# A change to a kernel

A Trainium2 kernel in Tile for eight cores. Each change is traced through the code before it is run; then its result is given, and at the end why.

## The inputs

From the reference program:

~~~python
kernel_name = 'mk_hybrid_d1_jaxref_r8_3efc69'
~~~

The reference program's inputs, by name, type and shape, before any split over the cores:

~~~text
L0_attn_a_x: bfloat16 [16, 256, 128]
L0_attn_a_Wq: bfloat16 [128, 128]
L0_attn_a_bq: bfloat16 [128]
L0_attn_a_Wk: bfloat16 [128, 128]
L0_attn_a_bk: bfloat16 [128]
L0_attn_a_Wv: bfloat16 [128, 128]
L0_attn_a_bv: bfloat16 [128]
L0_attn_a_Wo: bfloat16 [128, 128]
L0_attn_a_bo: bfloat16 [128]
L0_attn_a_nrope_freq: bfloat16 [1]
L0_attn_b_attn_w: bfloat16 [384, 128]
L0_attn_b_attn_b: bfloat16 [384]
L0_attn_b_out_w: bfloat16 [128, 128]
L0_attn_b_out_b: bfloat16 [128]
L0_ffn_w1_w: bfloat16 [512, 128]
L0_ffn_w1_s: bfloat16 [512]
L0_ffn_w2_w: bfloat16 [512, 128]
L0_ffn_w2_s: bfloat16 [512]
L0_ffn_h1_w: bfloat16 [512, 512]
L0_ffn_h1_s: bfloat16 [512]
L0_ffn_h2_w: bfloat16 [512, 512]
L0_ffn_h2_s: bfloat16 [512]
L0_ffn_w3_w: bfloat16 [128, 512]
L0_ffn_w3_s: bfloat16 [128]
~~~

## The kernel

This version passes the check below.

~~~python
import contextlib
import math
import numpy as np
import concourse.bass as bass
import concourse.tile as tile
from concourse import mybir
F32 = mybir.dt.float32
BF = mybir.dt.bfloat16
ACTF = mybir.ActivationFunctionType
ALU = mybir.AluOpType
PI = math.pi
EPS = 1e-5
BASE_FREQ = 10000.0
MIN_L = 1.0 - 17 / 100.0
SDT_L = (BASE_FREQ - MIN_L * BASE_FREQ) * 2.0
ROPE_SCALE = 2.0 * PI / 255.0
SET_EXP = "natural_log_exp_and_others"
SET_SILU = "silu_and_others"
SET_GELU = "gelu_and_others"
def input_shard_spec():
    return {"L0_attn_a_x": (("core_a", "core_b", "hbm"), None, None)}
def _consts():
    p = np.arange(128)
    d = p % 64
    spatial = d >= 32
    j = (d - 32) % 16
    c = np.zeros((128, 8), np.float32)
    c[:, 0] = np.where(spatial, -j / 16.0, 0.0)
    c[:, 1] = np.where(spatial, ROPE_SCALE, 0.0)
    for i in range(4):
        c[:, 3 + i] = (p // 8) % 4 == i
    return c
def kernel(tc: tile.TileContext, ins: dict, outs: list) -> None:
    nc = tc.nc
    out = outs[0][:, :, :]
    PE, ACT, DVE, POOL = nc.tensor, nc.scalar, nc.vector, nc.gpsimd
    g = lambda n: ins["L0_" + n][tuple(slice(None) for _ in ins["L0_" + n].shape)]
    with contextlib.ExitStack() as es:
        cp = es.enter_context(tc.sbuf_pool(name="cp", bufs=1))
        wk = es.enter_context(tc.sbuf_pool(name="wk", bufs=2))
        pp = es.enter_context(tc.psum_pool(name="pp", bufs=8))
        def ps_t(shape, dt=F32):
            return pp.tile(shape, dt, tag="ps", name="ps")
        last_act = [None]
        def chain(bi):
            if last_act[0] is not None:
                tc.add_manual_dep(
                    bi.ins, last_act[0],
                    mybir.DependencyInfo(mybir.DependencyClass.NoSync, mybir.DependencyReason.DATA),
                    reason="activation table order",
                )
            last_act[0] = bi.ins.name
            return bi
        act = lambda *a, **k: chain(ACT.activation(*a, **k))
        table = lambda n: chain(ACT.preload_act_table_set(n))
        table(SET_SILU)
        frq = cp.tile([128, 1], BF, name="frq")
        cst = cp.tile([128, 8], F32, name="cst")
        ctab = nc.inline_tensor(_consts(), name="ctab")
        xin = cp.tile([128, 2, 2, 128], BF, name="xin")
        wa = cp.tile([128, 4, 128], BF, name="wa")
        rows = cp.tile([1, 8, 128], BF, name="rows")
        srow = cp.tile([1, 17, 128], BF, name="srow")
        raw = {}
        for n, ot, idim in [("w1", 4, 128), ("w2", 4, 128), ("h1", 4, 512), ("h2", 4, 512), ("w3", 1, 512)]:
            raw[n] = cp.tile([128, ot, idim], BF, name="raw_" + n)
        rawb = cp.tile([128, 4, 128], BF, name="rawb")
        xv = g("attn_a_x").rearrange("b (p j) e -> b p j e", j=2)
        nc.sync.dma_start(out=xin[:, 0], in_=xv[0])
        nc.sync.dma_start(out=frq[:], in_=g("attn_a_nrope_freq")[:].partition_broadcast(128))
        nc.sync.dma_start(out=cst[:], in_=ctab[:, :])
        nc.sync.dma_start(out=xin[:, 1], in_=xv[1])
        wdma = lambda i, n: nc.sync.dma_start(out=wa[:, i], in_=g("attn_a_" + n)[:, :])
        rdma = lambda i, n: POOL.dma_start(out=rows[:, i], in_=g(n)[:].unsqueeze(0))
        rdma(0, "attn_a_bq")
        rdma(1, "attn_a_bk")
        wdma(0, "Wq")
        wdma(1, "Wk")
        wdma(2, "Wv")
        SC = {"w1": 0, "w2": 4, "h1": 8, "h2": 12, "w3": 16}
        for n in ["w1", "w2", "h1", "h2", "w3"]:
            nt = 1 if n == "w3" else 4
            POOL.dma_start(
                out=srow[:, SC[n] : SC[n] + nt].rearrange("o t p -> o (t p)"), in_=g(f"ffn_{n}_s")[:].unsqueeze(0)
            )
        fdma = lambda n: nc.sync.dma_start(out=raw[n][:], in_=g(f"ffn_{n}_w").rearrange("(t p) i -> p t i", p=128))
        fdma("w1")
        fdma("w2")
        wdma(3, "Wo")
        rdma(2, "attn_a_bv")
        rdma(3, "attn_a_bo")
        fdma("h1")
        fdma("h2")
        fdma("w3")
        aw = g("attn_b_attn_w").rearrange("(h c d) i -> c h d i", c=3, d=8)
        for c in range(3):
            nc.sync.dma_start(out=rawb[:, c], in_=aw[c])
        nc.sync.dma_start(out=rawb[:, 3], in_=g("attn_b_out_w")[:, :])
        ab = g("attn_b_attn_b").rearrange("(o h c d) -> o c h d", o=1, c=3, d=8)
        for c in range(3):
            nc.sync.dma_start(out=rows[:, 5 + c].rearrange("o (h d) -> o h d", d=8), in_=ab[:, c])
        nc.sync.dma_start(out=rows[:, 4], in_=g("attn_b_out_b")[:].unsqueeze(0))
        ident = cp.tile([128, 128], BF, name="ident")
        m01 = cp.tile([128, 128], BF, name="m01")
        ones = cp.tile([128, 256], BF, name="ones")
        bpi = cp.tile([128, 2], F32, name="bpi")
        eps = cp.tile([128, 1], F32, name="eps")
        nhalf = cp.tile([128, 2], F32, name="nhalf")
        wrot = cp.tile([128, 2, 128], BF, name="wrot")
        brot = cp.tile([1, 2, 128], BF, name="brot")
        tio = cp.tile([128, 2, 128], F32, name="tio")
        DVE.memset(ones[:], 1.0)
        DVE.memset(bpi[:, 0:1], -PI / 2)
        DVE.memset(bpi[:, 1:2], -PI / 4)
        DVE.memset(eps[:], EPS)
        DVE.memset(nhalf[:], -0.5)
        DVE.memset(wrot[:], 0.0)
        DVE.memset(brot[:], 0.0)
        POOL.affine_select(ident[:], ones[:, 0:128], pattern=[[1, 128]], compare_op=ALU.is_equal, fill=0.0, base=0, channel_multiplier=-1)
        POOL.iota(tio[:], pattern=[[1, 2], [2, 128]], base=0, channel_multiplier=0, allow_small_or_imprecise_dtypes=True)
        POOL.affine_select(m01[:], ones[:, 0:128], pattern=[[1, 128]], compare_op=ALU.is_ge, fill=0.0, base=0, channel_multiplier=-1)
        def ln_stats(X, first=False):
            st = wk.tile([128, 2, 6], F32, name="st")
            mv = wk.tile([128, 2, 2], F32, name="mv")
            rs = wk.tile([128, 2], F32, name="rs")
            for j in range(2):
                DVE.bn_stats(st[:, j], X[:, j])
            for j in range(2):
                DVE.bn_aggr(mv[:, j], st[:, j])
            if first:
                DVE.tensor_scalar(rs[:], mv[:, :, 1], EPS, None, op0=ALU.add)
                POOL.tensor_tensor(rs[:], rs[:], nhalf[:], op=ALU.pow)
            else:
                act(rs[:], mv[:, :, 1], ACTF.Ln, bias=eps[:])
                act(rs[:], rs[:], ACTF.Exp, scale=-0.5)
            return mv, rs
        def ln_norm(X, mv, rs):
            xn = wk.tile([128, 2, 128], BF, name="xn")
            tp = ps_t([128, 2, 128], BF)
            for j in range(2):
                DVE.tensor_scalar(xn[:, j], X[:, j], mv[:, j, 0:1], rs[:, j : j + 1], op0=ALU.subtract, op1=ALU.mult)
                PE.transpose(tp[:, j], xn[:, j], ident[:])
            return tp
        def ln_evac(tp, natural=False):
            xT = wk.tile([128, 2, 128], BF, name="xT")
            if natural:
                DVE.tensor_copy(xT[:].rearrange("p a b -> p (a b)").rearrange("p (t j) -> p j t", j=2), tp[:])
            else:
                DVE.tensor_copy(xT[:], tp[:])
            return xT[:].rearrange("p a b -> p (a b)")
        sg = cp.tile([128, 4], F32, name="sg")
        s2 = cp.tile([128, 256], F32, name="s2")
        s4 = cp.tile([128, 256], F32, name="s4")
        Ct = cp.tile([128, 256], BF, name="Ct")
        St = cp.tile([128, 256], BF, name="St")
        tv = tio[:].rearrange("p a b -> p (a b)")
        act(sg[:, 0:1], frq[:], ACTF.Tanh, scale=0.5)
        DVE.tensor_scalar(sg[:, 0:1], sg[:, 0:1], 0.5 * SDT_L, 0.5 * SDT_L + MIN_L * BASE_FREQ, op0=ALU.mult, op1=ALU.add)
        POOL.tensor_tensor(sg[:, 1:2], sg[:, 0:1], cst[:, 0:1], op=ALU.pow)
        DVE.tensor_scalar(sg[:, 2:3], sg[:, 1:2], cst[:, 1:2], 0.5, op0=ALU.mult, op1=ALU.mult)
        DVE.tensor_scalar(sg[:, 3:4], sg[:, 1:2], cst[:, 1:2], 0.25, op0=ALU.mult, op1=ALU.mult)
        X0 = [xin[:, b] for b in range(2)]
        lns = [ln_stats(X0[b], True) for b in range(2)]
        act(s2[:], tv, ACTF.Sin, bias=bpi[:, 0:1], scale=sg[:, 2:3])
        act(s4[:], tv, ACTF.Sin, bias=bpi[:, 1:2], scale=sg[:, 3:4])
        c2 = cp.tile([128, 256], F32, name="c2")
        c4 = cp.tile([128, 256], F32, name="c4")
        act(c2[:], s2[:], ACTF.Square)
        act(c4[:], s4[:], ACTF.Square)
        table(SET_EXP)
        lnt = [ln_norm(X0[b], *lns[b]) for b in range(2)]
        def rot(dst, src):
            v = dst.rearrange("p i (h s d) -> p (i h) s d", h=2, s=4)
            s = src.rearrange("p i (h s d) -> p (i h) s d", h=2, s=4)
            POOL.tensor_scalar(v[:, :, 2], s[:, :, 3], -1.0, None, op0=ALU.mult)
            POOL.tensor_copy(v[:, :, 3], s[:, :, 2])
        rot(brot[:], rows[:, 0:2])
        rot(wrot[:], wa[:, 0:2])
        xTa = [ln_evac(lnt[b]) for b in range(2)]
        DVE.tensor_scalar(Ct[:], c2[:], 2.0, -1.0, op0=ALU.mult, op1=ALU.add)
        DVE.tensor_scalar(c4[:], c4[:], 4.0, -2.0, op0=ALU.mult, op1=ALU.add)
        DVE.tensor_tensor(St[:], c4[:], s2[:], op=ALU.mult)
        T = {}
        scol = cp.tile([128, 17], BF, name="scol")
        evs = [0]
        def evac(dst, src):
            evs[0] += 1
            if evs[0] % 2:
                ACT.copy(dst, src)
            else:
                DVE.tensor_copy(dst, src)
        def scale_cols():
            ps = ps_t([128, 17])
            for i in range(17):
                PE.matmul(ps[:, i : i + 1], srow[0:1, i], ones[0:1, 0:1], start=True, stop=True)
            DVE.tensor_copy(scol[:], ps[:])
        def prep(n, ot, itiles):
            dst = T[n] = cp.tile([128, itiles, ot * 128], BF, name="T_" + n)
            dg = cp.tile([128, ot, 128], BF, name="dg_" + n)
            POOL.affine_select(
                dg[:], scol[:, SC[n] : SC[n] + ot].unsqueeze(2).to_broadcast([128, ot, 128]),
                pattern=[[0, ot], [1, 128]], compare_op=ALU.is_equal, fill=0.0, base=0, channel_multiplier=-1,
            )
            for i in range(itiles):
                ps = ps_t([128, ot, 128])
                for o in range(ot):
                    PE.matmul(ps[:, o], raw[n][:, o, i * 128 : (i + 1) * 128], dg[:, o], start=True, stop=True)
                evac(dst[:, i], ps[:].rearrange("p t o -> p (t o)"))
                yield
        Tb = cp.tile([128, 4, 128], BF, name="T_b")
        bo2 = cp.tile([1, 2, 128], BF, name="bo2")
        bcol = cp.tile([128, 8], BF, name="bcol")
        bcf = cp.tile([128, 2], F32, name="bcf")
        def bias_a():
            ps = ps_t([128, 8])
            for i in (2, 3):
                PE.matmul(ps[:, i : i + 1], rows[0:1, i], ones[0:1, 0:1], start=True, stop=True)
            DVE.tensor_copy(bcol[:, 2:4], ps[:, 2:4])
            pr = ps_t([1, 128])
            PE.matmul(pr[:], bcol[:, 2:3], wa[:, 3], start=True, stop=False)
            PE.matmul(pr[:], bcol[:, 3:4], ident[:], start=False, stop=True)
            DVE.tensor_copy(bo2[:, 0], pr[:])
        def prep_b():
            ps = ps_t([128, 4, 128], BF)
            for c in range(4):
                PE.transpose(ps[:, c], rawb[:, c], ident[:])
            DVE.tensor_copy(Tb[:], ps[:])
            yield
            ps = ps_t([128, 8])
            for i in (4, 5, 6, 7):
                PE.matmul(ps[:, i : i + 1], rows[0:1, i], ones[0:1, 0:1], start=True, stop=True)
            DVE.tensor_copy(bcol[:, 4:8], ps[:, 4:8])
            DVE.tensor_copy(bcf[:], ps[:, 5:7])
            pr = ps_t([1, 128])
            PE.matmul(pr[:], bcol[:, 7:8], Tb[:, 3], start=True, stop=False)
            PE.matmul(pr[:], bcol[:, 4:5], ident[:], start=False, stop=True)
            DVE.tensor_copy(bo2[:, 1], pr[:])
            yield
        def prep_all():
            scale_cols()
            yield
            yield from prep("w1", 4, 1)
            yield from prep("w2", 4, 1)
            bias_a()
            yield
            yield from prep("h1", 4, 4)
            yield from prep("h2", 4, 4)
            yield from prep("w3", 1, 4)
            yield from prep_b()
        def out_proj(oT, W, brow, X, natural):
            ps = ps_t([128, 2, 128])
            ov = oT.rearrange("p (t j) -> p j t", j=2) if natural else oT.rearrange("p (j t) -> p j t", j=2)
            for j in range(2):
                PE.matmul(ps[:, j], ov[:, j], W, start=True, stop=False)
                PE.matmul(ps[:, j], ones[0:1, 0:128], brow, start=False, stop=True)
            X1 = wk.tile([128, 2, 128], F32, name="X1", bufs=6)
            DVE.tensor_tensor(X1[:], ps[:], X[:], op=ALU.add)
            return X1
        def attn_a(b, X, xT, res):
            qk = []
            for i in range(2):
                ps = ps_t([128, 2, 256])
                PE.matmul(ps[:, 0], wa[:, i], xT, start=True, stop=False)
                PE.matmul(ps[:, 0], rows[0:1, i], ones[0:1, :], start=False, stop=True)
                PE.matmul(ps[:, 1], wrot[:, i], xT, start=True, stop=False)
                PE.matmul(ps[:, 1], brot[0:1, i], ones[0:1, :], start=False, stop=True)
                t1 = wk.tile([128, 256], BF, name="t1")
                t2 = wk.tile([128, 256], BF, name="t2")
                DVE.tensor_tensor(t1[:], ps[:, 0], Ct[:], op=ALU.mult)
                DVE.tensor_tensor(t2[:], ps[:, 1], St[:], op=ALU.mult)
                r = wk.tile([128, 256], BF, name=f"qk{i}")
                DVE.tensor_tensor(r[:], t1[:], t2[:], op=ALU.add)
                qk.append(r)
                yield
            q, k = qk
            pv = ps_t([128, 2, 2, 64])
            for kt in range(2):
                PE.matmul(pv[:, kt].rearrange("p h d -> p (h d)"), xT[:, kt * 128 : (kt + 1) * 128], wa[:, 2], start=True, stop=True)
            V = wk.tile([128, 2, 2, 65], BF, name="Va")
            POOL.memset(V[:, :, :, 64:65], 1.0)
            ACT.copy(V[:, :, :, 0:64], pv[:])
            P = wk.tile([128, 2, 2, 256], BF, name="Pa")
            for h in range(2):
                sp = ps_t([128, 2, 256])
                sl = slice(64 * h, 64 * h + 64)
                for kt in range(2):
                    PE.matmul(sp[:, kt], k[sl, kt * 128 : (kt + 1) * 128], q[sl, :], start=True, stop=True)
                act(P[:, h], sp[:], ACTF.Exp, scale=0.125)
                yield
            po = ps_t([128, 2, 2, 65])
            for t in range(2):
                for h in range(2):
                    for kt in range(2):
                        PE.matmul(po[:, t, h], P[:, h, kt, t * 128 : (t + 1) * 128], V[:, kt, h], start=kt == 0, stop=kt == 1)
            rc = wk.tile([128, 2, 2, 1], F32, name="rca")
            DVE.reciprocal(rc[:], po[:, :, :, 64:65])
            o = wk.tile([128, 4, 64], BF, name="oa")
            DVE.tensor_tensor(
                o[:], po[:, :, :, 0:64].rearrange("p t h d -> p (t h) d"),
                rc[:].rearrange("p t h o -> p (t h) o").to_broadcast([128, 4, 64]), op=ALU.mult,
            )
            yield
            tp = ps_t([128, 2, 128], BF)
            for t in range(2):
                PE.transpose(tp[:, t], o[:, 2 * t : 2 * t + 2].rearrange("p h d -> p (h d)"), ident[:])
            oT = wk.tile([128, 256], BF, name="oTa")
            DVE.tensor_copy(oT[:], tp[:].rearrange("p t q -> p (t q)"))
            res[b] = out_proj(oT[:], wa[:, 3], bo2[:, 0], X, False)
            yield
        def ffn(b, X, res, last=None):
            mv, rs = ln_stats(X)
            if b == 1:
                table(SET_SILU)
            yield
            tp = ln_norm(X, mv, rs)
            xT = ln_evac(tp)
            yield
            h = wk.tile([128, 4, 256], BF, name="h0")
            s = wk.tile([128, 4, 256], BF, name="s0")
            p1, p2 = [], []
            for hf in range(2):
                for ll, n in ((p1, "w1"), (p2, "w2")):
                    ps = ps_t([128, 2, 256])
                    for oo in range(2):
                        o = 2 * hf + oo
                        PE.matmul(ps[:, oo], T[n][:, 0, o * 128 : (o + 1) * 128], xT, start=True, stop=True)
                    ll.append(ps)
                sl = slice(2 * hf, 2 * hf + 2)
                act(s[:, sl], p1[hf][:], ACTF.Silu)
                DVE.tensor_tensor(h[:, sl], s[:, sl], p2[hf][:], op=ALU.mult)
            if b == 1:
                table(SET_GELU)
            yield
            for n in ("h1", "h2"):
                hn = wk.tile([128, 4, 256], BF, name="h_" + n)
                for hf in range(2):
                    ps = ps_t([128, 2, 256])
                    for oo in range(2):
                        o = 2 * hf + oo
                        for kt in range(4):
                            PE.matmul(ps[:, oo], T[n][:, kt, o * 128 : (o + 1) * 128], h[:, kt], start=kt == 0, stop=kt == 3)
                    act(hn[:, 2 * hf : 2 * hf + 2], ps[:], ACTF.Gelu)
                h = hn
                if n == "h2" and b == 1 and last is None:
                    table(SET_EXP)
                yield
            ps = ps_t([128, 2, 128])
            for j in range(2):
                for kt in range(4):
                    PE.matmul(ps[:, j], h[:, kt, j * 128 : (j + 1) * 128], T["w3"][:, kt], start=kt == 0, stop=kt == 3)
            if last is not None:
                DVE.tensor_tensor(last, ps[:], X[:], op=ALU.add)
            else:
                X1 = wk.tile([128, 2, 128], F32, name="X1", bufs=6)
                DVE.tensor_tensor(X1[:], ps[:], X[:], op=ALU.add)
                res[b] = X1
            yield
        def attn_b(b, X, res):
            mv, rs = ln_stats(X)
            yield
            tp = ln_norm(X, mv, rs)
            xT = ln_evac(tp, True)
            yield
            pq = ps_t([128, 2, 256])
            PE.matmul(pq[:, 0], Tb[:, 0], xT, start=True, stop=True)
            PE.matmul(pq[:, 1], Tb[:, 1], xT, start=True, stop=True)
            q = wk.tile([128, 256], BF, name="qb")
            k = wk.tile([128, 256], BF, name="kb")
            DVE.tensor_scalar(q[:], pq[:, 0], bcf[:, 0:1], None, op0=ALU.add)
            act(k[:], pq[:, 1], ACTF.Identity, bias=bcf[:, 1:2])
            qm = wk.tile([128, 4, 256], BF, name="qm")
            for i in range(4):
                DVE.tensor_scalar(qm[:, i], q[:], cst[:, 3 + i : 4 + i], None, op0=ALU.mult)
            pv = ps_t([128, 2, 128])
            for kt in range(2):
                PE.matmul(pv[:, kt], xT[:, kt * 128 : (kt + 1) * 128], Tb[:, 2], start=True, stop=True)
            V = wk.tile([128, 2, 16, 9], BF, name="Vb")
            POOL.memset(V[:, :, :, 8:9], 1.0)
            DVE.tensor_copy(V[:, :, :, 0:8], pv[:].rearrange("p t (h d) -> p t h d", d=8))
            yield
            P0 = wk.tile([128, 4, 4, 256], BF, name="P0")
            P1 = wk.tile([128, 4, 4, 128], BF, name="P1")
            sc = 1.0 / math.sqrt(8.0)
            mb = lambda n: m01[:].unsqueeze(1).to_broadcast([128, n, 128])
            for j in range(4):
                sl = slice(32 * j, 32 * j + 32)
                for i2 in range(2):
                    ps = ps_t([128, 2, 256])
                    PE.matmul(ps[:], k[sl, 0:128], qm[sl, 2 * i2 : 2 * i2 + 2, :], start=True, stop=True)
                    act(P0[:, j, 2 * i2 : 2 * i2 + 2], ps[:], ACTF.Exp, scale=sc)
                    pv0 = P0[:, j, 2 * i2 : 2 * i2 + 2, 0:128]
                    POOL.affine_select(pv0, pv0, pattern=[[0, 2], [1, 128]], compare_op=ALU.is_ge, fill=0.0, base=0, channel_multiplier=-1)
                    yield
                ps = ps_t([128, 4, 128])
                PE.matmul(ps[:], k[sl, 128:256], qm[sl, :, 128:256], start=True, stop=True)
                act(P1[:, j], ps[:], ACTF.Exp, scale=sc)
                DVE.tensor_tensor(P1[:, j], P1[:, j], mb(4), op=ALU.mult)
                yield
            po = ps_t([128, 2, 16, 9])
            for j in range(4):
                for i in range(4):
                    h = 4 * j + i
                    for t in range(2):
                        PE.matmul(po[:, t, h], P0[:, j, i, t * 128 : (t + 1) * 128], V[:, 0, h], start=True, stop=t == 0)
                        if t == 1:
                            PE.matmul(po[:, t, h], P1[:, j, i], V[:, 1, h], start=False, stop=True)
            rc = wk.tile([128, 2, 16, 1], F32, name="rcb")
            DVE.reciprocal(rc[:], po[:, :, :, 8:9])
            o = wk.tile([128, 2, 16, 8], BF, name="ob")
            DVE.tensor_tensor(
                o[:].rearrange("p t h d -> p (t h) d"),
                po[:, :, :, 0:8].rearrange("p t h d -> p (t h) d"),
                rc[:].rearrange("p t h o -> p (t h) o").to_broadcast([128, 32, 8]),
                op=ALU.mult,
            )
            yield
            tp = ps_t([128, 2, 128], BF)
            for t in range(2):
                PE.transpose(tp[:, t], o[:, t].rearrange("p h d -> p (h d)"), ident[:])
            oT = wk.tile([128, 256], BF, name="oTb")
            DVE.tensor_copy(oT[:], tp[:].rearrange("p t q -> p (t q)"))
            res[b] = out_proj(oT[:], Tb[:, 3], bo2[:, 1], X, True)
            yield
        def run(gens):
            gens = list(gens)
            while gens:
                for q in list(gens):
                    try:
                        next(q)
                    except StopIteration:
                        gens.remove(q)
        y = cp.tile([128, 2, 256], BF, name="y")
        every = cp.tile([128, 2, 8, 256], BF, name="every")
        r1, r2, r3 = [None] * 2, [None] * 2, [None] * 2
        run([attn_a(0, X0[0], xTa[0], r1), attn_a(1, X0[1], xTa[1], r1), prep_all()])
        run([ffn(0, r1[0], r2), ffn(1, r1[1], r2)])
        run([attn_b(0, r2[0], r3), attn_b(1, r2[1], r3)])
        run([ffn(b, r3[b], None, y[:, b].rearrange("p (j e) -> p j e", j=2)) for b in range(2)])
        ov = out.rearrange("(r b) (p j) e -> p b r (j e)", b=2, j=2)
        with tc.collective(replica_groups=[list(range(8))], shared_outs=[every[:]], sems=2) as cc:
            for b in range(2):
                inc = cc.remote_dma_broadcast_einops(every[:, b], y[:, b], remote_sem=cc.sems[b], repeat="R p f -> S p R f")
                cc.wait_inc(cc.sems[b], inc, acquire=[every[:, b]])
        for b in range(2):
            nc.sync.dma_start(out=ov[:, b], in_=every[:, b])
~~~

## The check

Each version is built for the chip and then run in the instruction-level simulator with its race detector on. The run must end, and the outputs must be finite and agree with the reference within bounds. A version can fail by a data race, a semaphore race, a deadlock, NaN or inf, wrong values, a read of memory that it has not written, or a refusal by the build. The simulator fills memory that was never written with NaN and refuses most reads of bytes that still belong to an earlier tile. Tile gives a tile its slot at its first write; tiles of one tag take their slots in the order in which the code first writes them, while other ready work may be reordered; a deadlock over slots is found when the kernel is built.

## Change 1, to the kernel above

~~~diff
--- before.py
+++ after.py
@@ -24,11 +24,9 @@
     d = p % 64
     spatial = d >= 32
     j = (d - 32) % 16
-    c = np.zeros((128, 8), np.float32)
+    c = np.zeros((128, 2), np.float32)
     c[:, 0] = np.where(spatial, -j / 16.0, 0.0)
     c[:, 1] = np.where(spatial, ROPE_SCALE, 0.0)
-    for i in range(4):
-        c[:, 3 + i] = (p // 8) % 4 == i
     return c
 def kernel(tc: tile.TileContext, ins: dict, outs: list) -> None:
     nc = tc.nc
@@ -38,9 +36,12 @@
     with contextlib.ExitStack() as es:
         cp = es.enter_context(tc.sbuf_pool(name="cp", bufs=1))
         wk = es.enter_context(tc.sbuf_pool(name="wk", bufs=2))
-        pp = es.enter_context(tc.psum_pool(name="pp", bufs=8))
+        pp = es.enter_context(tc.psum_pool(name="pp", bufs=6))
+        pw = es.enter_context(tc.psum_pool(name="pw", bufs=2))
         def ps_t(shape, dt=F32):
             return pp.tile(shape, dt, tag="ps", name="ps")
+        def pw_t(shape, dt=F32):
+            return pw.tile(shape, dt, tag="pw", name="pw")
         last_act = [None]
         def chain(bi):
             if last_act[0] is not None:
@@ -54,8 +55,33 @@
         act = lambda *a, **k: chain(ACT.activation(*a, **k))
         table = lambda n: chain(ACT.preload_act_table_set(n))
         table(SET_SILU)
+        ident = cp.tile([128, 128], BF, name="ident")
+        m01 = cp.tile([128, 128], BF, name="m01")
+        ones = cp.tile([128, 512], BF, name="ones")
+        bpi = cp.tile([128, 2], F32, name="bpi")
+        eps = cp.tile([128, 1], F32, name="eps")
+        nhalf = cp.tile([128, 2], F32, name="nhalf")
+        wrot = cp.tile([128, 2, 128], BF, name="wrot")
+        zb = cp.tile([128, 4, 128], BF, name="zb")
+        zo = cp.tile([128, 2, 128], BF, name="zo")
+        zq = cp.tile([128, 5, 128], BF, name="zq")
+        wqm = cp.tile([128, 4, 128], BF, name="wqm")
+        tio = cp.tile([128, 2, 128], F32, name="tio")
+        DVE.memset(ones[:], 1.0)
+        POOL.memset(zb[:], 0.0)
+        POOL.affine_select(ident[:], ones[:, 0:128], pattern=[[1, 128]], compare_op=ALU.is_equal, fill=0.0, base=0, channel_multiplier=-1)
+        DVE.memset(bpi[:, 0:1], -PI / 2)
+        DVE.memset(bpi[:, 1:2], -PI / 4)
+        DVE.memset(eps[:], EPS)
+        DVE.memset(nhalf[:], -0.5)
+        DVE.memset(wrot[:], 0.0)
+        DVE.memset(zo[:], 0.0)
+        POOL.iota(tio[:], pattern=[[1, 2], [2, 128]], base=0, channel_multiplier=0, allow_small_or_imprecise_dtypes=True)
+        warm = ps_t([128, 512])
+        for _ in range(8):
+            PE.matmul(warm[:], ones[:, 0:128], ones[:], start=True, stop=True)
         frq = cp.tile([128, 1], BF, name="frq")
-        cst = cp.tile([128, 8], F32, name="cst")
+        cst = cp.tile([128, 2], F32, name="cst")
         ctab = nc.inline_tensor(_consts(), name="ctab")
         xin = cp.tile([128, 2, 2, 128], BF, name="xin")
         wa = cp.tile([128, 4, 128], BF, name="wa")
@@ -65,61 +91,48 @@
         for n, ot, idim in [("w1", 4, 128), ("w2", 4, 128), ("h1", 4, 512), ("h2", 4, 512), ("w3", 1, 512)]:
             raw[n] = cp.tile([128, ot, idim], BF, name="raw_" + n)
         rawb = cp.tile([128, 4, 128], BF, name="rawb")
+        SC = {"w1": 0, "w2": 4, "h1": 8, "h2": 12, "w3": 16}
+        def sdma(eng, n):
+            nt = 1 if n == "w3" else 4
+            eng.dma_start(
+                out=srow[:, SC[n] : SC[n] + nt].rearrange("o t p -> o (t p)"), in_=g(f"ffn_{n}_s")[:].unsqueeze(0)
+            )
+        fdma = lambda n: nc.sync.dma_start(out=raw[n][:], in_=g(f"ffn_{n}_w").rearrange("(t p) i -> p t i", p=128))
+        wdma = lambda i, n: nc.sync.dma_start(out=wa[:, i], in_=g("attn_a_" + n)[:, :])
+        rdma = lambda dst, n: POOL.dma_start(out=dst, in_=g(n)[:].unsqueeze(0))
         xv = g("attn_a_x").rearrange("b (p j) e -> b p j e", j=2)
         nc.sync.dma_start(out=xin[:, 0], in_=xv[0])
         nc.sync.dma_start(out=frq[:], in_=g("attn_a_nrope_freq")[:].partition_broadcast(128))
         nc.sync.dma_start(out=cst[:], in_=ctab[:, :])
         nc.sync.dma_start(out=xin[:, 1], in_=xv[1])
-        wdma = lambda i, n: nc.sync.dma_start(out=wa[:, i], in_=g("attn_a_" + n)[:, :])
-        rdma = lambda i, n: POOL.dma_start(out=rows[:, i], in_=g(n)[:].unsqueeze(0))
-        rdma(0, "attn_a_bq")
-        rdma(1, "attn_a_bk")
+        rdma(zb[0:1, 0], "attn_a_bq")
+        rdma(zb[0:1, 1], "attn_a_bk")
+        sdma(POOL, "w1")
         wdma(0, "Wq")
         wdma(1, "Wk")
+        sdma(nc.sync, "w2")
+        fdma("w1")
         wdma(2, "Wv")
-        SC = {"w1": 0, "w2": 4, "h1": 8, "h2": 12, "w3": 16}
-        for n in ["w1", "w2", "h1", "h2", "w3"]:
-            nt = 1 if n == "w3" else 4
-            POOL.dma_start(
-                out=srow[:, SC[n] : SC[n] + nt].rearrange("o t p -> o (t p)"), in_=g(f"ffn_{n}_s")[:].unsqueeze(0)
-            )
-        fdma = lambda n: nc.sync.dma_start(out=raw[n][:], in_=g(f"ffn_{n}_w").rearrange("(t p) i -> p t i", p=128))
-        fdma("w1")
         fdma("w2")
+        sdma(nc.sync, "h1")
+        fdma("h1")
         wdma(3, "Wo")
-        rdma(2, "attn_a_bv")
-        rdma(3, "attn_a_bo")
-        fdma("h1")
+        sdma(nc.sync, "h2")
         fdma("h2")
+        sdma(nc.sync, "w3")
         fdma("w3")
-        aw = g("attn_b_attn_w").rearrange("(h c d) i -> c h d i", c=3, d=8)
-        for c in range(3):
-            nc.sync.dma_start(out=rawb[:, c], in_=aw[c])
-        nc.sync.dma_start(out=rawb[:, 3], in_=g("attn_b_out_w")[:, :])
-        ab = g("attn_b_attn_b").rearrange("(o h c d) -> o c h d", o=1, c=3, d=8)
-        for c in range(3):
-            nc.sync.dma_start(out=rows[:, 5 + c].rearrange("o (h d) -> o h d", d=8), in_=ab[:, c])
-        nc.sync.dma_start(out=rows[:, 4], in_=g("attn_b_out_b")[:].unsqueeze(0))
-        ident = cp.tile([128, 128], BF, name="ident")
-        m01 = cp.tile([128, 128], BF, name="m01")
-        ones = cp.tile([128, 256], BF, name="ones")
-        bpi = cp.tile([128, 2], F32, name="bpi")
-        eps = cp.tile([128, 1], F32, name="eps")
-        nhalf = cp.tile([128, 2], F32, name="nhalf")
-        wrot = cp.tile([128, 2, 128], BF, name="wrot")
-        brot = cp.tile([1, 2, 128], BF, name="brot")
-        tio = cp.tile([128, 2, 128], F32, name="tio")
-        DVE.memset(ones[:], 1.0)
-        DVE.memset(bpi[:, 0:1], -PI / 2)
-        DVE.memset(bpi[:, 1:2], -PI / 4)
-        DVE.memset(eps[:], EPS)
-        DVE.memset(nhalf[:], -0.5)
-        DVE.memset(wrot[:], 0.0)
-        DVE.memset(brot[:], 0.0)
-        POOL.affine_select(ident[:], ones[:, 0:128], pattern=[[1, 128]], compare_op=ALU.is_equal, fill=0.0, base=0, channel_multiplier=-1)
-        POOL.iota(tio[:], pattern=[[1, 2], [2, 128]], base=0, channel_multiplier=0, allow_small_or_imprecise_dtypes=True)
-        POOL.affine_select(m01[:], ones[:, 0:128], pattern=[[1, 128]], compare_op=ALU.is_ge, fill=0.0, base=0, channel_multiplier=-1)
-        def ln_stats(X, first=False):
+        def late_loads():
+            rdma(rows[0:1, 2], "attn_a_bv")
+            rdma(rows[0:1, 3], "attn_a_bo")
+            aw = g("attn_b_attn_w").rearrange("(h c d) i -> c h d i", c=3, d=8)
+            for c in range(3):
+                nc.sync.dma_start(out=rawb[:, c], in_=aw[c])
+            nc.sync.dma_start(out=rawb[:, 3], in_=g("attn_b_out_w")[:, :])
+            ab = g("attn_b_attn_b").rearrange("(o h c d) -> o c h d", o=1, c=3, d=8)
+            for c in range(3):
+                nc.sync.dma_start(out=rows[:, 5 + c].rearrange("o (h d) -> o h d", d=8), in_=ab[:, c])
+            nc.sync.dma_start(out=rows[:, 4], in_=g("attn_b_out_b")[:].unsqueeze(0))
+        def ln_stats(X, on_act):
             st = wk.tile([128, 2, 6], F32, name="st")
             mv = wk.tile([128, 2, 2], F32, name="mv")
             rs = wk.tile([128, 2], F32, name="rs")
@@ -127,21 +140,19 @@
                 DVE.bn_stats(st[:, j], X[:, j])
             for j in range(2):
                 DVE.bn_aggr(mv[:, j], st[:, j])
-            if first:
+            if on_act:
+                act(rs[:], mv[:, :, 1], ACTF.Ln, bias=eps[:])
+                act(rs[:], rs[:], ACTF.Exp, scale=-0.5)
+            else:
                 DVE.tensor_scalar(rs[:], mv[:, :, 1], EPS, None, op0=ALU.add)
                 POOL.tensor_tensor(rs[:], rs[:], nhalf[:], op=ALU.pow)
-            else:
-                act(rs[:], mv[:, :, 1], ACTF.Ln, bias=eps[:])
-                act(rs[:], rs[:], ACTF.Exp, scale=-0.5)
             return mv, rs
-        def ln_norm(X, mv, rs):
+        def ln_norm(X, mv, rs, natural=False):
             xn = wk.tile([128, 2, 128], BF, name="xn")
-            tp = ps_t([128, 2, 128], BF)
+            tp = pw_t([128, 2, 128], BF)
             for j in range(2):
                 DVE.tensor_scalar(xn[:, j], X[:, j], mv[:, j, 0:1], rs[:, j : j + 1], op0=ALU.subtract, op1=ALU.mult)
                 PE.transpose(tp[:, j], xn[:, j], ident[:])
-            return tp
-        def ln_evac(tp, natural=False):
             xT = wk.tile([128, 2, 128], BF, name="xT")
             if natural:
                 DVE.tensor_copy(xT[:].rearrange("p a b -> p (a b)").rearrange("p (t j) -> p j t", j=2), tp[:])
@@ -151,32 +162,31 @@
         sg = cp.tile([128, 4], F32, name="sg")
         s2 = cp.tile([128, 256], F32, name="s2")
         s4 = cp.tile([128, 256], F32, name="s4")
+        c2 = cp.tile([128, 256], F32, name="c2")
+        c4 = cp.tile([128, 256], F32, name="c4")
         Ct = cp.tile([128, 256], BF, name="Ct")
         St = cp.tile([128, 256], BF, name="St")
         tv = tio[:].rearrange("p a b -> p (a b)")
+        X0 = [xin[:, b] for b in range(2)]
         act(sg[:, 0:1], frq[:], ACTF.Tanh, scale=0.5)
         DVE.tensor_scalar(sg[:, 0:1], sg[:, 0:1], 0.5 * SDT_L, 0.5 * SDT_L + MIN_L * BASE_FREQ, op0=ALU.mult, op1=ALU.add)
         POOL.tensor_tensor(sg[:, 1:2], sg[:, 0:1], cst[:, 0:1], op=ALU.pow)
         DVE.tensor_scalar(sg[:, 2:3], sg[:, 1:2], cst[:, 1:2], 0.5, op0=ALU.mult, op1=ALU.mult)
         DVE.tensor_scalar(sg[:, 3:4], sg[:, 1:2], cst[:, 1:2], 0.25, op0=ALU.mult, op1=ALU.mult)
-        X0 = [xin[:, b] for b in range(2)]
-        lns = [ln_stats(X0[b], True) for b in range(2)]
         act(s2[:], tv, ACTF.Sin, bias=bpi[:, 0:1], scale=sg[:, 2:3])
         act(s4[:], tv, ACTF.Sin, bias=bpi[:, 1:2], scale=sg[:, 3:4])
-        c2 = cp.tile([128, 256], F32, name="c2")
-        c4 = cp.tile([128, 256], F32, name="c4")
         act(c2[:], s2[:], ACTF.Square)
         act(c4[:], s4[:], ACTF.Square)
         table(SET_EXP)
-        lnt = [ln_norm(X0[b], *lns[b]) for b in range(2)]
-        def rot(dst, src):
+        lns = [ln_stats(X0[b], False) for b in range(2)]
+        def rot(eng, dst, src):
             v = dst.rearrange("p i (h s d) -> p (i h) s d", h=2, s=4)
             s = src.rearrange("p i (h s d) -> p (i h) s d", h=2, s=4)
-            POOL.tensor_scalar(v[:, :, 2], s[:, :, 3], -1.0, None, op0=ALU.mult)
-            POOL.tensor_copy(v[:, :, 3], s[:, :, 2])
-        rot(brot[:], rows[:, 0:2])
-        rot(wrot[:], wa[:, 0:2])
-        xTa = [ln_evac(lnt[b]) for b in range(2)]
+            eng.tensor_scalar(v[:, :, 2], s[:, :, 3], -1.0, None, op0=ALU.mult)
+            eng.tensor_copy(v[:, :, 3], s[:, :, 2])
+        rot(DVE, zb[0:1, 2:4], zb[0:1, 0:2])
+        xTa = [ln_norm(X0[b], *lns[b]) for b in range(2)]
+        rot(DVE, wrot[:], wa[:, 0:2])
         DVE.tensor_scalar(Ct[:], c2[:], 2.0, -1.0, op0=ALU.mult, op1=ALU.add)
         DVE.tensor_scalar(c4[:], c4[:], 4.0, -2.0, op0=ALU.mult, op1=ALU.add)
         DVE.tensor_tensor(St[:], c4[:], s2[:], op=ALU.mult)
@@ -189,11 +199,16 @@
                 ACT.copy(dst, src)
             else:
                 DVE.tensor_copy(dst, src)
-        def scale_cols():
-            ps = ps_t([128, 17])
-            for i in range(17):
+        def scale_cols(ns):
+            ps = pw_t([128, 17])
+            a, z = SC[ns[0]], SC[ns[-1]] + (1 if ns[-1] == "w3" else 4)
+            for i in range(a, z):
                 PE.matmul(ps[:, i : i + 1], srow[0:1, i], ones[0:1, 0:1], start=True, stop=True)
-            DVE.tensor_copy(scol[:], ps[:])
+            if "w2" in ns:
+                DVE.tensor_copy(scol[:, 0:4], ps[:, 0:4])
+                DVE.tensor_scalar(scol[:, 4:8], ps[:, 4:8], 0.5, None, op0=ALU.mult)
+            else:
+                DVE.tensor_copy(scol[:, a:z], ps[:, a:z])
         def prep(n, ot, itiles):
             dst = T[n] = cp.tile([128, itiles, ot * 128], BF, name="T_" + n)
             dg = cp.tile([128, ot, 128], BF, name="dg_" + n)
@@ -201,58 +216,57 @@
                 dg[:], scol[:, SC[n] : SC[n] + ot].unsqueeze(2).to_broadcast([128, ot, 128]),
                 pattern=[[0, ot], [1, 128]], compare_op=ALU.is_equal, fill=0.0, base=0, channel_multiplier=-1,
             )
-            for i in range(itiles):
-                ps = ps_t([128, ot, 128])
-                for o in range(ot):
-                    PE.matmul(ps[:, o], raw[n][:, o, i * 128 : (i + 1) * 128], dg[:, o], start=True, stop=True)
-                evac(dst[:, i], ps[:].rearrange("p t o -> p (t o)"))
-                yield
+            if ot == 4:
+                for i in range(itiles):
+                    ps = pw_t([128, ot, 128])
+                    for o in range(ot):
+                        PE.matmul(ps[:, o], raw[n][:, o, i * 128 : (i + 1) * 128], dg[:, o], start=True, stop=True)
+                    evac(dst[:, i], ps[:].rearrange("p t o -> p (t o)"))
+            else:
+                ps = pw_t([128, itiles, 128])
+                for i in range(itiles):
+                    PE.matmul(ps[:, i], raw[n][:, 0, i * 128 : (i + 1) * 128], dg[:, 0], start=True, stop=True)
+                evac(dst[:], ps[:])
         Tb = cp.tile([128, 4, 128], BF, name="T_b")
-        bo2 = cp.tile([1, 2, 128], BF, name="bo2")
         bcol = cp.tile([128, 8], BF, name="bcol")
-        bcf = cp.tile([128, 2], F32, name="bcf")
         def bias_a():
-            ps = ps_t([128, 8])
+            ps = pw_t([128, 8])
             for i in (2, 3):
                 PE.matmul(ps[:, i : i + 1], rows[0:1, i], ones[0:1, 0:1], start=True, stop=True)
             DVE.tensor_copy(bcol[:, 2:4], ps[:, 2:4])
-            pr = ps_t([1, 128])
+            pr = pw_t([1, 128])
             PE.matmul(pr[:], bcol[:, 2:3], wa[:, 3], start=True, stop=False)
             PE.matmul(pr[:], bcol[:, 3:4], ident[:], start=False, stop=True)
-            DVE.tensor_copy(bo2[:, 0], pr[:])
+            DVE.tensor_copy(zo[0:1, 0], pr[:])
+        def split_heads(dst, src):
+            d = dst.rearrange("p i (g k d) -> p i g k d", k=4, d=8)
+            s = src.rearrange("p (g k d) -> p g k d", k=4, d=8)
+            for i in range(4):
+                POOL.tensor_copy(d[:, i, :, i], s[:, :, i])
         def prep_b():
-            ps = ps_t([128, 4, 128], BF)
+            POOL.memset(wqm[:], 0.0)
+            POOL.memset(zq[:], 0.0)
+            split_heads(zq[0:1, 0:4], rows[0:1, 5])
+            POOL.tensor_copy(zq[0:1, 4], rows[0:1, 6])
+            ps = pw_t([128, 4, 128], BF)
             for c in range(4):
                 PE.transpose(ps[:, c], rawb[:, c], ident[:])
             DVE.tensor_copy(Tb[:], ps[:])
-            yield
-            ps = ps_t([128, 8])
-            for i in (4, 5, 6, 7):
+            split_heads(wqm[:], Tb[:, 0])
+            ps = pw_t([128, 8])
+            for i in (4, 7):
                 PE.matmul(ps[:, i : i + 1], rows[0:1, i], ones[0:1, 0:1], start=True, stop=True)
             DVE.tensor_copy(bcol[:, 4:8], ps[:, 4:8])
-            DVE.tensor_copy(bcf[:], ps[:, 5:7])
-            pr = ps_t([1, 128])
+            pr = pw_t([1, 128])
             PE.matmul(pr[:], bcol[:, 7:8], Tb[:, 3], start=True, stop=False)
             PE.matmul(pr[:], bcol[:, 4:5], ident[:], start=False, stop=True)
-            DVE.tensor_copy(bo2[:, 1], pr[:])
-            yield
-        def prep_all():
-            scale_cols()
-            yield
-            yield from prep("w1", 4, 1)
-            yield from prep("w2", 4, 1)
-            bias_a()
-            yield
-            yield from prep("h1", 4, 4)
-            yield from prep("h2", 4, 4)
-            yield from prep("w3", 1, 4)
-            yield from prep_b()
-        def out_proj(oT, W, brow, X, natural):
-            ps = ps_t([128, 2, 128])
+            DVE.tensor_copy(zo[0:1, 1], pr[:])
+        def out_proj(oT, W, z, X, natural):
+            ps = pw_t([128, 2, 128])
             ov = oT.rearrange("p (t j) -> p j t", j=2) if natural else oT.rearrange("p (j t) -> p j t", j=2)
             for j in range(2):
-                PE.matmul(ps[:, j], ov[:, j], W, start=True, stop=False)
-                PE.matmul(ps[:, j], ones[0:1, 0:128], brow, start=False, stop=True)
+                PE.matmul(ps[:, j], ones[:, 0:128], z, start=True, stop=False)
+                PE.matmul(ps[:, j], ov[:, j], W, start=False, stop=True)
             X1 = wk.tile([128, 2, 128], F32, name="X1", bufs=6)
             DVE.tensor_tensor(X1[:], ps[:], X[:], op=ALU.add)
             return X1
@@ -260,10 +274,9 @@
             qk = []
             for i in range(2):
                 ps = ps_t([128, 2, 256])
-                PE.matmul(ps[:, 0], wa[:, i], xT, start=True, stop=False)
-                PE.matmul(ps[:, 0], rows[0:1, i], ones[0:1, :], start=False, stop=True)
-                PE.matmul(ps[:, 1], wrot[:, i], xT, start=True, stop=False)
-                PE.matmul(ps[:, 1], brot[0:1, i], ones[0:1, :], start=False, stop=True)
+                for r, w in ((0, wa), (1, wrot)):
+                    PE.matmul(ps[:, r], zb[:, 2 * r + i], ones[:, 0:256], start=True, stop=False)
+                    PE.matmul(ps[:, r], w[:, i], xT, start=False, stop=True)
                 t1 = wk.tile([128, 256], BF, name="t1")
                 t2 = wk.tile([128, 256], BF, name="t2")
                 DVE.tensor_tensor(t1[:], ps[:, 0], Ct[:], op=ALU.mult)
@@ -271,7 +284,6 @@
                 r = wk.tile([128, 256], BF, name=f"qk{i}")
                 DVE.tensor_tensor(r[:], t1[:], t2[:], op=ALU.add)
                 qk.append(r)
-                yield
             q, k = qk
             pv = ps_t([128, 2, 2, 64])
             for kt in range(2):
@@ -279,6 +291,7 @@
             V = wk.tile([128, 2, 2, 65], BF, name="Va")
             POOL.memset(V[:, :, :, 64:65], 1.0)
             ACT.copy(V[:, :, :, 0:64], pv[:])
+            yield
             P = wk.tile([128, 2, 2, 256], BF, name="Pa")
             for h in range(2):
                 sp = ps_t([128, 2, 256])
@@ -286,7 +299,7 @@
                 for kt in range(2):
                     PE.matmul(sp[:, kt], k[sl, kt * 128 : (kt + 1) * 128], q[sl, :], start=True, stop=True)
                 act(P[:, h], sp[:], ACTF.Exp, scale=0.125)
-                yield
+            yield
             po = ps_t([128, 2, 2, 65])
             for t in range(2):
                 for h in range(2):
@@ -299,37 +312,32 @@
                 o[:], po[:, :, :, 0:64].rearrange("p t h d -> p (t h) d"),
                 rc[:].rearrange("p t h o -> p (t h) o").to_broadcast([128, 4, 64]), op=ALU.mult,
             )
-            yield
-            tp = ps_t([128, 2, 128], BF)
+            tp = pw_t([128, 2, 128], BF)
             for t in range(2):
                 PE.transpose(tp[:, t], o[:, 2 * t : 2 * t + 2].rearrange("p h d -> p (h d)"), ident[:])
             oT = wk.tile([128, 256], BF, name="oTa")
             DVE.tensor_copy(oT[:], tp[:].rearrange("p t q -> p (t q)"))
-            res[b] = out_proj(oT[:], wa[:, 3], bo2[:, 0], X, False)
-            yield
-        def ffn(b, X, res, last=None):
-            mv, rs = ln_stats(X)
-            if b == 1:
-                table(SET_SILU)
-            yield
-            tp = ln_norm(X, mv, rs)
-            xT = ln_evac(tp)
+            res[b] = out_proj(oT[:], wa[:, 3], zo[:, 0], X, False)
+            yield
+        def ffn(b, src, res, on_act, last=None):
+            X = src[b]
+            mv, rs = ln_stats(X, on_act)
+            xT = ln_norm(X, mv, rs)
             yield
             h = wk.tile([128, 4, 256], BF, name="h0")
-            s = wk.tile([128, 4, 256], BF, name="s0")
-            p1, p2 = [], []
             for hf in range(2):
-                for ll, n in ((p1, "w1"), (p2, "w2")):
+                pr = []
+                for n in ("w1", "w2"):
                     ps = ps_t([128, 2, 256])
                     for oo in range(2):
                         o = 2 * hf + oo
                         PE.matmul(ps[:, oo], T[n][:, 0, o * 128 : (o + 1) * 128], xT, start=True, stop=True)
-                    ll.append(ps)
-                sl = slice(2 * hf, 2 * hf + 2)
-                act(s[:, sl], p1[hf][:], ACTF.Silu)
-                DVE.tensor_tensor(h[:, sl], s[:, sl], p2[hf][:], op=ALU.mult)
-            if b == 1:
-                table(SET_GELU)
+                    pr.append(ps)
+                th = wk.tile([128, 2, 256], F32, name="th")
+                s = wk.tile([128, 2, 256], F32, name="s0")
+                act(th[:], pr[0][:], ACTF.Tanh, scale=0.5)
+                DVE.scalar_tensor_tensor(s[:], th[:], 1.0, pr[0][:], op0=ALU.add, op1=ALU.mult)
+                DVE.tensor_tensor(h[:, 2 * hf : 2 * hf + 2], s[:], pr[1][:], op=ALU.mult)
             yield
             for n in ("h1", "h2"):
                 hn = wk.tile([128, 4, 256], BF, name="h_" + n)
@@ -341,10 +349,8 @@
                             PE.matmul(ps[:, oo], T[n][:, kt, o * 128 : (o + 1) * 128], h[:, kt], start=kt == 0, stop=kt == 3)
                     act(hn[:, 2 * hf : 2 * hf + 2], ps[:], ACTF.Gelu)
                 h = hn
-                if n == "h2" and b == 1 and last is None:
-                    table(SET_EXP)
                 yield
-            ps = ps_t([128, 2, 128])
+            ps = pw_t([128, 2, 128])
             for j in range(2):
                 for kt in range(4):
                     PE.matmul(ps[:, j], h[:, kt, j * 128 : (j + 1) * 128], T["w3"][:, kt], start=kt == 0, stop=kt == 3)
@@ -355,22 +361,26 @@
                 DVE.tensor_tensor(X1[:], ps[:], X[:], op=ALU.add)
                 res[b] = X1
             yield
-        def attn_b(b, X, res):
-            mv, rs = ln_stats(X)
-            yield
-            tp = ln_norm(X, mv, rs)
-            xT = ln_evac(tp, True)
-            yield
-            pq = ps_t([128, 2, 256])
-            PE.matmul(pq[:, 0], Tb[:, 0], xT, start=True, stop=True)
-            PE.matmul(pq[:, 1], Tb[:, 1], xT, start=True, stop=True)
-            q = wk.tile([128, 256], BF, name="qb")
+        def attn_b(b, src, res, on_act):
+            X = src[b]
+            mv, rs = ln_stats(X, on_act)
+            xT = ln_norm(X, mv, rs, True)
+            qm = wk.tile([128, 4, 256], BF, name="qm")
             k = wk.tile([128, 256], BF, name="kb")
-            DVE.tensor_scalar(q[:], pq[:, 0], bcf[:, 0:1], None, op0=ALU.add)
-            act(k[:], pq[:, 1], ACTF.Identity, bias=bcf[:, 1:2])
-            qm = wk.tile([128, 4, 256], BF, name="qm")
-            for i in range(4):
-                DVE.tensor_scalar(qm[:, i], q[:], cst[:, 3 + i : 4 + i], None, op0=ALU.mult)
+            for half in range(2):
+                pq = ps_t([128, 2, 256])
+                for ii in range(2):
+                    i = 2 * half + ii
+                    PE.matmul(pq[:, ii], zq[:, i], ones[:, 0:256], start=True, stop=False)
+                    PE.matmul(pq[:, ii], wqm[:, i], xT, start=False, stop=True)
+                if half == 0:
+                    pk = ps_t([128, 256])
+                    PE.matmul(pk[:], zq[:, 4], ones[:, 0:256], start=True, stop=False)
+                    PE.matmul(pk[:], Tb[:, 1], xT, start=False, stop=True)
+                    DVE.tensor_copy(qm[:, 0:2], pq[:])
+                    DVE.tensor_copy(k[:], pk[:])
+                else:
+                    DVE.tensor_copy(qm[:, 2:4], pq[:])
             pv = ps_t([128, 2, 128])
             for kt in range(2):
                 PE.matmul(pv[:, kt], xT[:, kt * 128 : (kt + 1) * 128], Tb[:, 2], start=True, stop=True)
@@ -380,6 +390,7 @@
             yield
             P0 = wk.tile([128, 4, 4, 256], BF, name="P0")
             P1 = wk.tile([128, 4, 4, 128], BF, name="P1")
+            po = pw_t([128, 2, 16, 9])
             sc = 1.0 / math.sqrt(8.0)
             mb = lambda n: m01[:].unsqueeze(1).to_broadcast([128, n, 128])
             for j in range(4):
@@ -390,20 +401,17 @@
                     act(P0[:, j, 2 * i2 : 2 * i2 + 2], ps[:], ACTF.Exp, scale=sc)
                     pv0 = P0[:, j, 2 * i2 : 2 * i2 + 2, 0:128]
                     POOL.affine_select(pv0, pv0, pattern=[[0, 2], [1, 128]], compare_op=ALU.is_ge, fill=0.0, base=0, channel_multiplier=-1)
-                    yield
                 ps = ps_t([128, 4, 128])
                 PE.matmul(ps[:], k[sl, 128:256], qm[sl, :, 128:256], start=True, stop=True)
                 act(P1[:, j], ps[:], ACTF.Exp, scale=sc)
                 DVE.tensor_tensor(P1[:, j], P1[:, j], mb(4), op=ALU.mult)
-                yield
-            po = ps_t([128, 2, 16, 9])
-            for j in range(4):
                 for i in range(4):
                     h = 4 * j + i
                     for t in range(2):
                         PE.matmul(po[:, t, h], P0[:, j, i, t * 128 : (t + 1) * 128], V[:, 0, h], start=True, stop=t == 0)
                         if t == 1:
                             PE.matmul(po[:, t, h], P1[:, j, i], V[:, 1, h], start=False, stop=True)
+            yield
             rc = wk.tile([128, 2, 16, 1], F32, name="rcb")
             DVE.reciprocal(rc[:], po[:, :, :, 8:9])
             o = wk.tile([128, 2, 16, 8], BF, name="ob")
@@ -413,29 +421,63 @@
                 rc[:].rearrange("p t h o -> p (t h) o").to_broadcast([128, 32, 8]),
                 op=ALU.mult,
             )
-            yield
             tp = ps_t([128, 2, 128], BF)
             for t in range(2):
                 PE.transpose(tp[:, t], o[:, t].rearrange("p h d -> p (h d)"), ident[:])
             oT = wk.tile([128, 256], BF, name="oTb")
             DVE.tensor_copy(oT[:], tp[:].rearrange("p t q -> p (t q)"))
-            res[b] = out_proj(oT[:], Tb[:, 3], bo2[:, 1], X, True)
-            yield
-        def run(gens):
-            gens = list(gens)
-            while gens:
-                for q in list(gens):
-                    try:
-                        next(q)
-                    except StopIteration:
-                        gens.remove(q)
+            res[b] = out_proj(oT[:], Tb[:, 3], zo[:, 1], X, True)
+            yield
         y = cp.tile([128, 2, 256], BF, name="y")
         every = cp.tile([128, 2, 8, 256], BF, name="every")
         r1, r2, r3 = [None] * 2, [None] * 2, [None] * 2
-        run([attn_a(0, X0[0], xTa[0], r1), attn_a(1, X0[1], xTa[1], r1), prep_all()])
-        run([ffn(0, r1[0], r2), ffn(1, r1[1], r2)])
-        run([attn_b(0, r2[0], r3), attn_b(1, r2[1], r3)])
-        run([ffn(b, r3[b], None, y[:, b].rearrange("p (j e) -> p j e", j=2)) for b in range(2)])
+        A = [attn_a(b, X0[b], xTa[b], r1) for b in range(2)]
+        next(A[0]), next(A[1])
+        late_loads()
+        scale_cols(("w1", "w2"))
+        prep("w1", 4, 1)
+        prep("w2", 4, 1)
+        next(A[0]), next(A[1])
+        scale_cols(("h1", "h2", "w3"))
+        prep("h1", 4, 4)
+        bias_a()
+        next(A[0]), next(A[1])
+        F = [ffn(b, r1, r2, b == 0) for b in range(2)]
+        next(F[0])
+        next(F[1])
+        table(SET_GELU)
+        prep("h2", 4, 4)
+        prep("w3", 1, 4)
+        next(F[0])
+        next(F[0])
+        next(F[1])
+        POOL.affine_select(m01[:], ones[:, 0:128], pattern=[[1, 128]], compare_op=ALU.is_ge, fill=0.0, base=0, channel_multiplier=-1)
+        prep_b()
+        next(F[0])
+        next(F[1])
+        next(F[0])
+        B = [attn_b(b, r2, r3, False) for b in range(2)]
+        next(B[0])
+        next(F[1])
+        table(SET_EXP)
+        next(F[1])
+        next(B[0])
+        next(B[1])
+        next(B[0])
+        next(B[1])
+        G = [ffn(b, r3, None, False, y[:, b].rearrange("p (j e) -> p j e", j=2)) for b in range(2)]
+        next(G[0])
+        next(B[1])
+        table(SET_GELU)
+        next(G[0])
+        next(G[1])
+        next(G[0])
+        next(G[1])
+        next(G[0])
+        next(G[1])
+        next(G[0])
+        next(G[1])
+        next(G[1])
         ov = out.rearrange("(r b) (p j) e -> p b r (j e)", b=2, j=2)
         with tc.collective(replica_groups=[list(range(8))], shared_outs=[every[:]], sems=2) as cc:
             for b in range(2):
~~~

### Trace

1. The diff, in order.
- `_consts` and `cst` shrink from 8 to 2 columns.
- PSUM: `pp` goes from 8 to 6 bufs. A new pool `pw` has 2 bufs, tag `pw`, through `pw_t`.
- Setup moves up. `ones` grows to 512 columns; `zb`, `zo`, `zq` and `wqm` are new; `warm` takes eight matmuls.
- Loads are reordered. bq and bk go to `zb[0:1, 0]` and `zb[0:1, 1]`, and `late_loads` fills `rows` 2 to 7 and `rawb`.
- `ln_stats` takes `on_act`; `ln_norm` absorbs `ln_evac` and uses `pw`; `rot` runs on DVE.
- `scale_cols(ns)` works in parts, with w2 scaled by 0.5. `prep` is no longer a generator, and w3 goes into one tile.
- `bias_a` and `prep_b` write `zo`. `prep_b` transposes only rows 4 and 7 into columns and fills `zq` and `wqm`.
- `out_proj`, the q/k projections and `attn_b` add biases through K=128 matmuls. The FFN uses Tanh in place of Silu. `po` moves to `pw`.
- `run` is replaced by explicit `next` calls.

2. Are the `cst` columns past 1 still read? The old readers were `cst[:, 3 + i : 4 + i]` in `attn_b`, and those lines are deleted. The rest read `cst[:, 0:1]` and `cst[:, 1:2]`. The DMA is [128, 2] to [128, 2]. Closed.

3. PSUM space: 6 + 2 tiles, each padded to one bank, is 8 banks. The largest shapes are `[128, 512]` F32, `[128, 2, 256]` and `[128, 4, 128]`, each 2048 bytes. `po` is 2·16·9·4 = 1152 bytes. All fit a bank.

4. Warm matmuls: `ones[:, 0:128]` by `ones[:]` gives N=512 in one bank, and `ones` is memset first. Nothing reads `warm`, so its slot frees after its last write. Closed by `DVE.memset(ones[:], 1.0)` standing ahead of them.

5. Does `zb` have every byte before it is used? `POOL.memset(zb[:], 0.0)` covers all partitions. The DMAs then overwrite row 0 of blocks 0 and 1, and `rot(DVE, zb[0:1, 2:4], zb[0:1, 0:2])` fills sections 2 and 3 of blocks 2 and 3, leaving zeros in sections 0 and 1 as `brot` had. The product of `zb[:, 2 * r + i]` with `ones[:, 0:256]` sums 128 rows, of which only row 0 is nonzero, so it equals the bias. For r=0 the blocks are 0 and 1; for r=1 they are 2 and 3. Right.

6. `zo`: a DVE memset to zero, then `zo[0:1, 0]` from `bias_a` and `zo[0:1, 1]` from `prep_b`. `out_proj` opens with `ones[:, 0:128]` by `z` (start) and adds the projection (stop). For j=0 the group closes before j=1 starts in the same bank, so clearing the bits there harms no open sum: the Trainium skill's PSUM page says that `first_mm` clears bits, not data.

7. `scale_cols(("w1","w2"))`: a=0, z=8; matmuls write columns 0 to 7, and the copies read 0:4 and 4:8. Second call: a=8, z=17; columns 8 to 16 are written and `ps[:, a:z]` is read. Every column read was written in that tile. The `srow` pieces w1, w2, h1, h2, w3 all have an `sdma` call.

8. `prep`: for w1, itiles=1; for h1, i=0, 2, 3 each write four o blocks and evacuate 512 columns. For w3, four blocks go into `[128, 4, 128]` and `evac(dst[:], ps[:])` matches `T_w3` [128, 4, 128]. Closed.

9. FFN arithmetic: silu(x) = 0.5·x·(1 + tanh(x/2)). `s` = (th + 1)·x, and the 0.5 sits in scol 4:8, the w2 scale. The product is right. `scalar_tensor_tensor` reads `th` in SBUF and `pr[0]` in PSUM, so only one tensor input is PSUM. The following multiply is also one and one.

10. `bias_a`: `for i in (2, 3)` writes columns 2 and 3, and the copy reads `ps[:, 2:4]`. Those rows come from `rdma(rows[0:1, 2], ...)` and `rdma(rows[0:1, 3], ...)`. Closed.

11. `prep_b`, first half. `zq` and `wqm` are zeroed whole. `split_heads(zq[0:1, 0:4], rows[0:1, 5])` views 128 as g=4, k=4, d=8; i=0 copies heads 0, 4, 8, 12, and i=3 copies 3, 7, 11, 15. That matches the removed mask `(p // 8) % 4 == i`. `rows` 5 and 6 are loaded in `late_loads`. `Tb` is written by the copy of four transposes before `split_heads(wqm[:], Tb[:, 0])`.

12. `prep_b`, second half. A new tile `ps = pw_t([128, 8])` is taken. `for i in (4, 7)` writes only `ps[:, 4:5]` and `ps[:, 7:8]`. The next line is `DVE.tensor_copy(bcol[:, 4:8], ps[:, 4:8])`. Are columns 5 and 6 written by anything? The old loop ran over `(4, 5, 6, 7)`; the new loop skips 5 and 6, and no other instruction writes this tile.

13. Could the slot hold something harmless there? Columns 5 and 6 are bytes 20 to 27 of the bank. Both `pw` slots have served before: `ln_norm`, `scale_cols`, `prep`, `bias_a` and the `[128, 4, 128]` transpose tile. Large tiles such as those of `prep` wrote bytes 20 to 27. So the copy reads bytes that still belong to an earlier tile. Matmul clearing does not help, since it touches bits and not data. That nobody later reads `bcol[:, 5:7]` (only 7:8 and 4:5 are used) does not matter, because the copy itself is the read.

14. Slots of `pw`, in case a deadlock at build comes first. `po` of B[0] is first written in its second `next`. Then B[1]'s `ln_norm` uses the other slot, B[0]'s third step reads `po` out and `out_proj` takes a slot, and B[1]'s `po` is written. G[0]'s `ln_norm` takes the other slot and B[1] finishes. At most one `po` is live together with one short tile, and each short tile's reader needs no later `pw` tile. In `prep_b`, `ps` is evacuated before `pr` needs its result. No cycle.

15. `pp` with 6: each FFN half takes two tiles and `attn_b` at most three before evacuation. Each reader stands right behind its tile. Fine.

16. `next` counts: A yields three times and gets three. FFN yields five: F[0] gets 1; 2, 3; 4; 5. F[1] gets 1; 2; 3; 4; 5. `r2[0]` is set before B[0]'s first step, `r2[1]` before B[1]'s. B gets three each, `r3[0]` is set before G[0] and `r3[1]` before G[1]. G gets five each. No StopIteration and no None.

17. Table order: Ln and Exp of F[0] run under `SET_EXP`. The Gelus of F[1] end before `table(SET_EXP)`, and B's Exps end before the second `table(SET_GELU)`. Whether the gelu set holds Tanh, the Trainium skill does not list; its ScalarE page says that a back-end pass puts loads before activations that need one. That is no stronger than step 13's finding.

18. Forecast. Prologue, slots, arithmetic and schedule hold up. The copy of `ps[:, 4:8]` after writes to columns 4 and 7 only is met on every schedule, since no reordering can supply columns 5 and 6. The simulator should refuse that read of unwritten or foreign PSUM bytes before any value is compared.

Verdict before the run: it reads memory that it has not written, or goes out of bounds (chance of passing: 3 in 100).

### Result

The version read memory that it had not written, or went out of bounds.

~~~text
concourse.bass_interp.WorkerFailure: Worker process crashed during simulation: 1 (exit code 1), 2 (exit code 1), 3 (exit code 1), 4 (exit code 1), 5 (exit code 1), 6 (exit code 1), 7 (exit code 1), 8 (exit code 1)
Worker 1 raised RuntimeError: Attempt to read data for psum tensor pw_598 (id: 48) accessed memory that's potentially conflicting with
- pw_498 (line 44, id: 35)
(The other workers' errors are in this exception's `raised`, and on stderr.)
~~~

## Trying a fix

Steps 12 and 13 found this fault. `pw_598` (id 48) is likely the `[128, 8]` tile of `prep_b`, whose columns 5 and 6 are never written; `pw_498` (id 35), made at line 44 in `pw_t`, is the earlier tile still owning bytes there. Only columns 4 and 7 need copying.

~~~diff
--- before.py
+++ after.py
@@ -257,5 +257,6 @@
             for i in (4, 7):
                 PE.matmul(ps[:, i : i + 1], rows[0:1, i], ones[0:1, 0:1], start=True, stop=True)
-            DVE.tensor_copy(bcol[:, 4:8], ps[:, 4:8])
+            for i in (4, 7):
+                DVE.tensor_copy(bcol[:, i : i + 1], ps[:, i : i + 1])
             pr = pw_t([1, 128])
             PE.matmul(pr[:], bcol[:, 7:8], Tb[:, 3], start=True, stop=False)
~~~

Each copy now reads one column that a matmul wrote, and the later matmuls read only `bcol[:, 7:8]` and `bcol[:, 4:5]`. One small DVE instruction is added; no tile and no slot changes. The other partial tiles, in `scale_cols` and `bias_a`, are read only where written. The remaining risk is a fault that this early stop hid, in the attention or FFN steps after `prep_b`; their step counts and slots were recounted without a finding. Chance of passing: 91 in 100.

The patched version passed the check.

The run confirms that, with the single copy split into one for column 4 and one for column 7, the check finds nothing further in the steps after `prep_b`. The stray read is gone, so the patch cures the fault; it was not run on a chip. It keeps the loop over `(4, 7)` and gives up one extra DVE instruction. Restoring `(4, 5, 6, 7)` would also write the gap, at two more matmuls.

## Why change 1 failed

The deciding rule is stated with the check: most reads of bytes that still belong to an earlier tile are refused, and this copy is such a read, whether or not anything uses the copied values.

In the first kernel the same copy was safe because its loop ran over `(4, 5, 6, 7)`, so every copied column had a writer in that tile.

On a chip only stale numbers would reach `bcol[:, 5:7]`, and the code uses only `bcol[:, 7:8]` and `bcol[:, 4:5]` afterwards. By the code, only the checker objects; not run.

The trace in hindsight. The forecast was right. Step 12 decided it by setting the written columns 4 and 7 against the copied `ps[:, 4:8]`; step 13 added the reused slots and noted that the unused `bcol` columns do not excuse the read. Both hold.

Step 8 has a false detail: it lists i=0, 2, 3 for h1, but `prep("h1", 4, 4)` runs `for i in range(itiles)` over i=0, 1, 2, 3, and i=1 writes its four blocks too. Its conclusion that every evacuated column is written holds.

Step 17 left open whether the gelu set holds Tanh, and leaned on a back-end pass. The patched version keeps those lines and passes, so they trip nothing in this check; the pass does not show whether the gelu set holds Tanh. The pass also bears out steps 14 and 15, which found no deadlock over slots.

To carry over. When a loop that fills columns of a PSUM tile is narrowed, compare the columns still written with the slice the evacuating copy reads; a gap fails the check in a reused slot even if nothing uses the copied columns.
